# A change to a kernel

A Trainium2 kernel in raw Bass. Each change is traced through the code before it is run; then its result is given, and at the end why.

## The inputs

The reference program's inputs, by name, type and shape:

~~~text
x: float32 [12500, 32]
src: int32 [400000]
dst: int32 [400000]
edge_attr_16: float32 [400000, 16]
edge_attr_32: float32 [400000, 32]
L0_gnn_w1a: float32 [48, 96]
L0_gnn_b1a: float32 [96]
L0_gnn_w1b: float32 [96, 96]
L0_gnn_b1b: float32 [96]
L0_gnn_w2a: float32 [128, 48]
L0_gnn_b2a: float32 [48]
L0_gnn_w2b: float32 [48, 32]
L0_gnn_b2b: float32 [32]
L1_gnn_eps: float32 [1]
~~~

## The kernel

This version passes the check below. Parts that the changes do not touch are left out, as marked.

~~~python
from collections import namedtuple
from contextlib import ExitStack
import concourse.bass as bass
from concourse import mybir
P = 128
WINDOW = 48
WINDOW_SHARE_BITS = 16
WINDOW_SHARE = -(-(1 << WINDOW_SHARE_BITS) // WINDOW)
TILES = 5
CHUNK = TILES * P
SLOTS = 5
ROW_PAD = SLOTS
# ... lines 13 to 24 left out
Pick = namedtuple("Pick", "slot tile row place")
# ... lines 26 to 37 left out
def step_on(turn, steps):
    return Turn(turn.half, turn.offset + steps)
# ... lines 40 to 46 left out
def since(homes, n):
    count = len(homes)
    for back in range(1, count + 1):
        if homes[(n - back) % count] == homes[n]:
            return back
def gnn_kernel(nc, x, src_cols, src_picks, dst_cols, dst_rows, edge16, edge32, w1a, b1a, w1b_t, b1b,
# ... lines 53 to 62 left out
    ITERS = CHUNKS // SLOTS
# ... lines 64 to 76 left out
    AHEAD = 3
# ... lines 78 to 103 left out
    with ExitStack() as ctx:
# ... lines 105 to 160 left out
        bank = [ctx.enter_context(nc.psum_tensor(f"bank{k}", [P, PSUM_COLS], F32)) for k in range(8)]
# ... lines 162 to 201 left out
        def rows_of_batch(picks, b):
            rows = [pick.row for pick in picks if pick.slot in BATCH_SLOTS[b]]
# ... lines 204 to 253 left out
        def segments(blocks):
            for j in range(PIECES):
                piece = piece_blocks(j)
                first, last = max(piece.start, blocks.start), min(piece.stop, blocks.stop)
                if first < last:
                    yield j, slice(first - piece.start, last - piece.start), slice(first - blocks.start, last - blocks.start)
# ... lines 260 to 271 left out
        def subtract_high(engine, blocks, high, p):
            for j, of_piece, of_step in segments(blocks):
                whole_blocks = slice(blocks.start + of_step.start, blocks.start + of_step.stop)
                last = engine.tensor_tensor(piece_of(part_low, j)[:, :, of_piece].rearrange("p f b -> p b f"),
                                            hidden[0:NP, whole_blocks, :], high[:, of_step, :], ALU.subtract)
            last.then_inc(p["split"], 1)
        def copy_high(blocks, high, p):
            for j, of_piece, of_step in segments(blocks):
                last = nc.scalar.copy(piece_of(part_high, j)[:, :, of_piece].rearrange("p f b -> p b f"),
                                      high[:, of_step, :])
            last.then_inc(p["high_copied"], 1)
# ... lines 283 to 575 left out
        def sum_near_windows(layer, scope):
# ... lines 577 to 579 left out
            multiplied = sem("multiplied") if layer == 0 else None
# ... lines 581 to 583 left out
            rectified = sem(f"rectified{layer}")
# ... lines 585 to 588 left out
            PICKS = [len(some) for some in picks]
            ROUND = sum(PICKS)
# ... lines 591 to 598 left out
            picks_copied = sem("picks_copied") if layer == 0 else None
# ... lines 600 to 644 left out
            def batch_hot(b, parity):
                first = PIECES * P * sum(pick.slot < BATCH_SLOTS[b][0] for pick in picks[1])
                rows = rows_of_batch(picks[parity], b)
                return owner_hot[0:NP, first:first + PIECES * P * (rows.stop - rows.start)]
            def pick_hot(pick, j, parity):
                b = BATCH_OF_SLOT[pick.slot]
                hots = batch_hot(b, parity).rearrange("p (j s e) -> p j s e", j=PIECES, e=P)
                return hots[:, j, pick.row - rows_of_batch(picks[parity], b).start, :]
            if layer == 0:
                LOOK, SELECT = 3, 3
                edge_home = [k % 3 for k in range(SLOTS)]
                pick_home = [5 + n % 2 for n in range(ROUND)]
                wide_home = [0, 1, 2, 0, 1] * 2
            else:
                LOOK, SELECT = 2, 1
# ... lines 660 to 671 left out
            placed_home = [n % 2 for n in range(ROUND)]
# ... lines 673 to 676 left out
            def picks_of(k, turn):
                return [n for n, pick in enumerate(picks[odd(turn)]) if pick.slot == k]
            def tiles_in(k, parity):
                return TILES - sum(pick.slot == k for pick in picks[parity])
            def picks_before(turn):
                return before(turn, *PICKS)
            def chunks_before(turn):
                return before(turn, SLOTS, SLOTS)
# ... lines 685 to 688 left out
            def picks_ahead(k, turn):
                if layer == 0:
                    return sum(pick.slot < k - 1 for pick in picks[odd(turn)]) - (k == 0)
                return sum(pick.slot < k for pick in picks[odd(turn)])
            def at(turn, k):
                return step_on(turn, k // SLOTS), k % SLOTS
# ... lines 695 to 711 left out
            FIRST, BEFORE_LAST, LAST = Turn(0, 0), Turn(0, ITERS - 2), Turn(0, ITERS - 1)
            HALVES = (ITERS - 1) // 2
            with nc.Block(no_gpsimd_drain=True) as block:
# ... lines 715 to 735 left out
                        sp.wait_ge(owners_out, ROWS_MOVED)
                        load_owners(0, owner_in, owners_in[0][0])
                    else:
                        sp.wait_ge(hidden_read, 1)
                        load_owners(1, owners_of(Turn(0, 1)), owners_in[1][1])
                    if layer == 0:
                        sp.dma_start(destinations[:, :, :], dst_cols).then_inc(destinations_in, 16)
                        exchange_bounds()
                        sp.dma_start(eps_col[:, :], eps.partition_broadcast(P)).then_inc(late_weights_in, 16)
                        sp.dma_start(bias_self[:, :], b2a.partition_broadcast(P)).then_inc(late_weights_in, 16)
                        for j in range(2):
                            sp.dma_start(w_out[j * R_PAD:j * R_PAD + H2, j, :], w2b).then_inc(late_weights_in, 16)
                            sp.dma_start(w_out[j * R_PAD + H2:j * R_PAD + H2C, j, :],
                                         b2b.unsqueeze(0)).then_inc(late_weights_in, 16)
                    if layer == 0:
                        with sp.Fori(0, ITERS - 1) as i:
                            sp.wait_ge(squares_up, NBATCHES * i + NBATCHES)
                            load_owners(i + 1, owner_in, owners_in[0][0])
                    else:
                        def load_second_next(turn):
                            i = number(turn)
                            sp.wait_ge(squares_up, NBATCHES * i + NBATCHES)
                            load_owners(i + 2, owners_of(turn), owners_in[1][odd(turn)])
                        with sp.Fori(0, HALVES - 1) as half:
                            load_second_next(Turn(half, 0))
                            load_second_next(Turn(half, 1))
                        load_second_next(Turn(0, ITERS - 3))
                    if layer:
                        for part in range(OUT_PARTS):
                            sp.wait_ge(joined, (part + 1) * BATCHES // OUT_PARTS)
                            move_rows(sp, lambda rows: out_view[rows, out_blocks(part), :],
                                      lambda rows: nodes[rows, out_blocks(part), :], stored)
                        sp.wait_ge(stored, ROWS_MOVED * OUT_PARTS)
                @block.gpsimd
                def _(pool):
                    def gathers(k, turn, first=False):
                        if layer == 0:
                            pool.wait_ge(rectified, chunks_before(turn) + (k + 1))
                        elif not first:
                            pool.wait_ge(added, chunks_before(turn) + (k + 1))
                        if not first:
                            if k == 0:
                                pool.wait_ge(indexed, number(turn))
                            pool.wait_ge(pieces_summed, picks_before(turn) + (ROUND + picks_ahead(k, turn)))
                        pool.sem_inc(opened, 1)
                        for t in range(tiles_in(k, odd(turn))):
                            if t == tiles_in(k, odd(turn)) // 2 and not first:
                                pool.wait_ge(halves_summed, picks_before(turn) + (picks_ahead(k, turn) + 1))
                                pool.sem_inc(opened, 1)
                            pool.indirect_dma_start(
                                gathered_rows(k, row)[:, t, :], None, table,
                                bass.IndirectOffsetOnAxis(ap=index(k, odd(turn))[:, t:t + 1], axis=0)
                            ).then_inc(gather_in[k], 16)
                    for k in range(SLOTS):
                        gathers(k, FIRST, first=True)
                    with pool.Fori(0, HALVES) as half:
                        count_ahead(pool, half)
                        for offset in (1, 2):
                            for k in range(SLOTS):
                                gathers(k, Turn(half, offset))
                    if layer:
                        pool.wait_ge(summed, SLOTS * ITERS + SLOTS)
                        for q in range(BATCHES):
                            if by_pool(q):
                                line_up(nc.gpsimd.tensor_copy, pool, q, lined_by_pool)
                @block.tensor
                def _(pe):
                    def sum_pieces(n, turn, early=False):
                        pick, home = picks[odd(turn)][n], place_in_round(n, turn)
                        if n == picks_of(BATCH_SLOTS[BATCH_OF_SLOT[pick.slot]][0], turn)[0]:
                            pe.wait_ge(owners_hot[BATCH_OF_SLOT[pick.slot]], number(turn) + 1)
                        if early or layer and since(pick_home, home) < 6:
                            pe.wait_ge(pieces_placed, picks_before(turn) + (n + ROUND + 1 - since(pick_home, home)))
                        for m, (j, part) in enumerate(products_of_a_pick):
                            rows = piece_of(part, j)
                            last = nc.tensor.matmul(
                                bank[pick_home[home]][:, 0:PITCH * D].rearrange(
                                    "p (f b) -> p f b", b=PITCH)[:, :, 0:rows.shape[2]],
                                pick_hot(pick, j, odd(turn)), rows,
                                start=(m == 0), stop=(m == len(products_of_a_pick) - 1))
# ... lines 816 to 830 stand in the diff
                    def scatter(k, turn):
                        pe.wait_ge(rectified, chunks_before(turn) + (k + SLOTS + 1))
                        pe.wait_ge(hot, chunks_before(turn) + (k + 1))
                        pe.wait_ge(summed, chunks_before(turn) + (k + SLOTS + 1 - len(window_banks)))
                        for t in range(TILES):
                            last = nc.tensor.matmul(bank[window_home(k, turn)][0:summands, 0:WINDOW],
                                                    summand(k, t), onehot[k][:, t, :],
                                                    start=(t == 0), stop=(t == TILES - 1))
                        last.then_inc(windows, 1)
                    def chunks(turn, first=False, last=False):
                        for k in range(SLOTS):
                            if not (last and k + LOOK >= SLOTS):
# ... lines 843 to 848 stand in the diff
                                    turn_pick(n, later)
# ... lines 850 to 858 stand in the diff
                    if layer == 0:
                        pe.sem_inc(multiplied, SLOTS)
                        pe.sem_inc(picks_turned, ROUND)
                        pe.wait_ge(mean_weights_in, 16 * N_MEAN_WEIGHTS)
                        nc.tensor.matmul(bank[window_banks[1]][0:SUMS, 0:H2], w1b_ext_t[0:H1, :], w2a_low[0:H1, :],
                                         start=True, stop=True).then_inc(w_mean_made, 1)
                    for k in range(LOOK):
                        for n in picks_of(k, FIRST):
                            sum_pieces(n, FIRST, early=layer == 0 and n >= 2)
# ... lines 868 to 874 stand in the diff
                    with pe.Fori(0, HALVES - 1) as half:
                        count_ahead(pe, half)
                        chunks(Turn(half, 1))
                        chunks(Turn(half, 2))
                    chunks(BEFORE_LAST)
                    chunks(LAST, last=True)
                    scatter(SLOTS - 1, LAST)
                    if layer:
                        for q in range(BATCHES):
                            if q >= len(bank):
                                pe.wait_ge(joined, q - len(bank) + 1)
                            pe.wait_ge(lined_by_pool if by_pool(q) else lined_by_scalar, lined_count(q))
                            for j in range(BATCH):
                                last = nc.tensor.transpose(bank[q % len(bank)][0:NP, j * P:(j + 1) * P],
                                                           lined_rows(q)[:, j, :], ident[:, :])
                            last.then_inc(turned, 1)
                @block.scalar
                def _(act):
                    def make_hots(b, turn):
                        i, past = number(turn), step_on(turn, -1)
                        used = [n for k in BATCH_SLOTS[b] for n in picks_of(k, past)]
                        if b == 0:
                            wait_for_owners(act, turn)
                        if layer and b < 2:
                            act.wait_ge(pieces_summed, picks_before(past) + (ROUND + used[-1] + 1))
                        whole_batch = batch_hot(b, odd(turn))
                        hots = whole_batch.rearrange("p (j e) -> p j e", j=PIECES)
                        rows = owners_of(turn)[0:NP, rows_of_batch(picks[odd(turn)], b), :].rearrange("p r e -> p (r e)")
                        for j in range(PIECES):
                            last = nc.scalar.activation(hots[:, j, :], rows, ACT.Square,
                                                        bias=minus_piece[0:NP, j:j + 1], scale=1.0)
                        last.then_inc(squares_up, 1)
                        act.wait_ge(squares_up, NBATCHES * i + (b + 1))
                        nc.scalar.activation(whole_batch, whole_batch.bitcast(F32), ACT.Relu, bias=1.0,
                                             scale=-1.0).then_inc(owners_hot[b], 1)
                    def copy_pick(n, turn):
                        slot = picks[odd(turn)][n].slot
                        act.wait_ge(picks_turned, picks_before(turn) + (n + ROUND + 1))
                        nc.scalar.copy(edge_t(slot, odd(turn))[PICK_ROW:P, :], bank[7][PICK_ROW:P, 0:P]
                                       ).then_inc(picks_copied, 1)
                    def rectify(k, turn):
                        if layer:
                            act.wait_ge(rows_split, chunks_before(turn) + (k + 1))
                            nc.scalar.activation(message_parts[:, k, :, 0:2 * D], message[k][:, :, 0:2 * D],
                                                 ACT.Relu).then_inc(rectified, 1)
                        else:
                            act.wait_ge(added, chunks_before(turn) + (k + SLOTS + 1))
                            tiles = tiles_in(k, odd(turn))
                            nc.scalar.activation(message[k][:, TILES - 1, 0:row],
                                                 bank[edge_home[k]][:, (TILES - 1) * H1:TILES * H1], ACT.Relu)
                            nc.scalar.activation(message[k][:, 0:tiles, 0:row], gathered_rows(k, row)[:, 0:tiles, :],
                                                 ACT.Relu).then_inc(rectified, 1)
                    def load_edges(turn):
                        i, slots = number(turn), slots_of(odd(turn))
                        if layer == 0:
                            act.dma_start(edges[0:EDGE_ROWS, slots, 0:P],
                                          edge16[bass.ds(SLOTS * i, SLOTS), :, :].rearrange("k d e -> d k e")
                                          ).then_inc(edge_in, 16)
                        else:
                            act.dma_start(edges[:, slots, :],
                                          edge32[bass.ds(SLOTS * i, SLOTS), :, :, :].rearrange("k p t d -> p k (t d)")
# ... lines 936 to 948 stand in the diff
                                        make_hots(b, step_on(turn, 1))
                    act.sem_inc(rectified, SLOTS)
                    if layer == 0:
                        act.sem_inc(picks_copied, ROUND)
                        make_hots(0, FIRST)
                        make_hots(1, FIRST)
                        act.wait_ge(bounds_ready, 2)
                        nc.scalar.copy(sums[:, SCRATCH_EDGES:SCRATCH_ROWS],
                                       zero_col[:, 0:1].broadcast_to([P, SCRATCH_ROWS - SCRATCH_EDGES])
                                       ).then_inc(cleared_low, 1)
                        for k in range(2):
                            for n in picks_of(k, FIRST):
                                copy_pick(n, FIRST)
                        make_hots(2, FIRST)
                    else:
                        make_hots(0, FIRST)
                        make_hots(1, FIRST)
                        make_hots(2, FIRST)
                    with act.Fori(0, HALVES) as half:
                        count_ahead(act, half)
                        chunks(Turn(half, 0))
                        chunks(Turn(half, 1))
                    chunks(LAST, last=True)
                    if layer:
                        act.wait_ge(summed, SLOTS * ITERS + SLOTS)
                        for q in range(BATCHES):
                            if not by_pool(q):
                                line_up(nc.scalar.copy, act, q, lined_by_scalar)
                @block.vector
                def _(dve):
                    def find_extremes():
                        dve.wait_ge(rows_in, ROWS_MOVED * SLOTS)
                        nc.vector.tensor_reduce(low[0:ITERS, :], by_iter[0:ITERS, :, :], AX.X, ALU.min
                                                ).then_inc(extremes, 1)
                        nc.vector.tensor_reduce(high[0:ITERS, :], by_iter[0:ITERS, :, :], AX.X, ALU.max
                                                ).then_inc(extremes, 1)
                        dve.wait_ge(extremes, 2)
                    def find_bounds():
                        nc.vector.memset(low_i[:, :], 0).then_inc(bound_steps, 1)
                        nc.vector.memset(far_n[:, :], 0).then_inc(bound_steps, 1)
                        dve.wait_ge(bound_steps, 2)
                        nc.vector.tensor_scalar(low_i[0:ITERS, 0:SLOTS], low[0:ITERS, :], 0.0, float(N - 1), ALU.max,
                                                ALU.min).then_inc(bounds_ready, 1)
                        nc.vector.tensor_tensor(far_i[0:ITERS, 0:SLOTS], high[0:ITERS, :], low[0:ITERS, :],
                                                ALU.subtract).then_inc(bound_steps, 1)
                        dve.wait_ge(bound_steps, 3)
                        nc.vector.tensor_scalar(far_i[0:ITERS, 0:SLOTS], far_i[0:ITERS, 0:SLOTS],
                                                float(WINDOW_SHARE), None, ALU.mult).then_inc(bound_steps, 1)
                        dve.wait_ge(bound_steps, 4)
                        nc.vector.tensor_single_scalar(far_n[0:ITERS, 0:SLOTS], far_i[0:ITERS, 0:SLOTS],
                                                       WINDOW_SHARE_BITS, ALU.arith_shift_right
                                                       ).then_inc(bounds_ready, 1)
                    def find_offsets():
                        dve.wait_ge(bounds_in, 48)
                        dve.wait_ge(destinations_in, 16)
                        nc.vector.tensor_tensor(offsets, destinations[:, :, :],
                                                spread(base_all[:, :], TILES, 2), ALU.subtract).then_inc(offset_ready, 1)
                        dve.wait_ge(offset_ready, 1)
                    def finish_preparation():
                        nc.vector.tensor_reduce(far_max[:, :], fars[:, :], AX.X, ALU.max).then_inc(farthest, 1)
                        dve.wait_ge(late_weights_in, 16 * N_LATE_WEIGHTS)
                        nc.vector.tensor_scalar(one_eps[:, :], eps_col[:, :], 1.0, None, ALU.add)
                        nc.vector.tensor_tensor(self_part[0:NP, :, :], self_part[0:NP, :, :],
                                                spread(bias_self[0:NP, :], BLOCKS, 1), ALU.add)
                        dve.wait_ge(farthest, 1)
                        nc.vector.tensor_copy(far_flag[:, :], far_max[:, :])
                    def select(n, turn, early=False):
                        pick, place = picks[odd(turn)][n], place_in_round(n, turn)
                        placed = placed_rows[placed_home[place]]
                        done = picks_before(turn)
                        dve.wait_ge(pieces_summed, done + (n + ROUND + 1))
                        if early:
                            dve.wait_ge(picked, done + (n + ROUND + 1 - since(placed_home, place)))
                        if n == 0:
                            dve.wait_ge(laid_out, 2 * number(turn) + 2)
                        nc.vector.scalar_tensor_tensor(
                            out=placed[:, :, :], in0=spread(window_f[:, 0:PITCH], D, 1),
                            scalar=places_now[:, odd(turn), pick.place:pick.place + 1],
                            in1=bank[pick_home[place]][:, 0:PITCH * D].rearrange("p (f b) -> p f b", f=D),
                            op0=ALU.is_equal, op1=ALU.mult).then_inc(pieces_placed, 1)
                        dve.wait_ge(pieces_placed, done + (n + ROUND + 1))
                        if layer == 0:
                            rows = wide_rows[wide_home[place]][:, PICK_ROW:P]
                        else:
                            rows = gathered_rows(pick.slot, row)[:, pick.tile, :]
# ... lines 1034 to 1038 left out
                    def add_edges(k, turn):
                        counts = [16 * tiles_in(k, parity) for parity in range(2)]
                        dve.wait_ge(gather_in[k], before(turn, *counts) + counts[odd(turn)])
                        if layer == 0:
                            dve.wait_ge(multiplied, chunks_before(turn) + (k + SLOTS + 1))
                            tiles = tiles_in(k, odd(turn))
                            other = bank[edge_home[k]][:, 0:tiles * H1].rearrange("p (t n) -> p t n", n=H1)
                        else:
                            if k == 0:
                                dve.wait_ge(edge_in, 16 * number(turn) + 16)
                            dve.wait_ge(picked, picks_before(turn) + (picks_of(k, turn)[-1] + ROUND + 1))
# ... lines 1050 to 1054 left out
                    def split_rows(k, turn):
                        rows = row_sums(k, turn)
                        high, low_rest = message[k][:, :, 0:D], message[k][:, :, D:2 * D]
                        dve.wait_ge(added, chunks_before(turn) + (k + SLOTS + 1))
# ... lines 1059 to 1061 left out
                        dve.wait_ge(rows_masked, chunks_before(turn) + (k + 1))
# ... lines 1063 to 1068 left out
                    def add_window(k, turn, base):
                        dve.wait_ge(windows, chunks_before(turn) + (k + SLOTS + 1))
                        dve.wait_ge(summed, chunks_before(turn) + (k + SLOTS))
# ... lines 1072 to 1085 left out
                    def chunks(turn, first=False, last=False):
                        skipped = 2 if first else 0
                        bases_now = window_bases(SLOTS * number(turn) - 2 + skipped, SLOTS - skipped)
                        if not last:
                            next_indices(step_on(turn, 1))
                            lay_out(step_on(turn, 1))
                        for k in range(SLOTS):
                            earlier, slot = at(turn, k - 2)
# ... lines 1094 to 1098 left out
                            if closes:
                                add_window(slot, earlier, base)
                            mark(k, turn)
                            if not (last and k + SELECT >= SLOTS):
                                later, slot = at(turn, k + SELECT)
                                for n in picks_of(slot, later):
                                    select(n, later)
# ... lines 1106 to 1109 left out
                    dve.sem_inc(pieces_placed, ROUND)
                    dve.sem_inc(picked, ROUND)
# ... lines 1112 to 1124 left out
                    lay_out(FIRST)
                    for k in range(SELECT):
                        for n in picks_of(k, FIRST):
                            select(n, FIRST, early=n >= 2)
                    if layer == 0:
                        dve.wait_ge(cleared_low, 1)
                    chunks(FIRST, first=True)
# ... lines 1132 to 1138 left out
                    chunks(LAST, last=True)
# ... lines 1140 to 1155 left out
        def sum_far_windows(layer):
# ... lines 1157 to 1159 left out
            near = [TILES - sum(pick.slot == k for pick in LAYER_PICKS[0][0]) for k in range(SLOTS)]
# ... lines 1161 to 1213 left out
            def add_window(base, w):
                with nc.Block() as block:
# ... lines 1216 to 1228 left out
                    def _(pe):
                        pe.wait_ge(hot, 1)
                        for t in range(TILES):
                            last = nc.tensor.matmul(bank[3][0:width, 0:WINDOW], message[0][:, t, 0:width],
                                                    far_onehot[:, t, :], start=(t == 0), stop=(t == TILES - 1))
                        last.then_inc(window, 1)
                clear(moved, hot, window)
            some = nc.values_load(far_flag[0:1, 0:1], min_val=0, max_val=N)
            with nc.If(some > 0):
                with nc.Fori(0, ITERS) as i:
                    for k in range(SLOTS):
                        chunk_messages(i, k)
                        base = nc.values_load(bases[0:1, bass.ds(ROW_PAD * i + k, 1)], min_val=0, max_val=N - 1)
                        last = nc.values_load(fars[0:1, bass.ds(ROW_PAD * i + k, 1)], min_val=0,
                                              max_val=(N - 1) // WINDOW)
                        with nc.Fori(1, last + 1) as w:
# ... lines 1245 to 1252 left out
        def update_nodes(scope):
            inverse = sb("inverse", [P, 2, BATCH], scope=scope)
            update = sb("update", [P, AHEAD, BATCH, R_PAD], scope=scope)
# ... lines 1256 to 1285 left out
            TURN, OUTPUT = AHEAD, AHEAD + 2
            def blocks(q):
                return slice(q * BATCH, (q + 1) * BATCH)
            with nc.Block(no_gpsimd_drain=True) as block:
                @block.tensor
                def _(pe):
                    def mean(q):
# ... lines 1293 to 1295 left out
                        for j in range(BATCH):
                            last = nc.tensor.matmul(bank[q % AHEAD][0:NP, j * P:(j + 1) * P],
                                                    lined_sums[0:SUMS, q % LINED, j, :], w_mean[0:SUMS, :],
                                                    start=True, stop=True)
                        last.then_inc(means, 1)
                    def turn(q):
# ... lines 1302 to 1306 left out
                        for j in range(PAIRS):
                            last = nc.tensor.transpose(
# ... lines 1309 to 1311 left out
                        last.then_inc(turned, 1)
# ... lines 1313 to 1315 left out
                    for q in range(BATCHES):
# ... lines 1317 to 1321 left out
                        for j in range(PAIRS):
                            last = nc.tensor.matmul(bank[OUTPUT + q % 2][0:NP, j * P:(j + 1) * P],
# ... lines 1324 to 1326 left out
                        last.then_inc(outputs, 1)
# ... lines 1328 to 1330 left out
                def _(act):
                    def rectify(q):
                        act.wait_ge(shifted, q + 1)
                        nc.scalar.activation(update[0:NP, q % AHEAD, :, 0:H2], update[0:NP, q % AHEAD, :, 0:H2],
                                             ACT.Relu).then_inc(updates, 1)
# ... lines 1336 to 1344 left out
                    rectify(0)
                    for q in range(BATCHES):
                        if q + 1 < BATCHES:
                            rectify(q + 1)
# ... lines 1349 to 1486 left out
~~~

## The check

Each version is built for the chip and then run in the instruction-level simulator with its race detector on. The run must end, and the outputs must be finite and agree with the reference within bounds. A version can fail by a data race, a semaphore race, a deadlock, NaN or inf, wrong values, a read of memory that it has not written, or a refusal by the build. The simulator fills memory that was never written with NaN and refuses most reads of bytes that still belong to an earlier tile. The race detector takes semaphore waits and drains, with what follows from them, as order. Queue order serves between TensorE's matmuls and transposes, except in the row-tile case below; on another engine it does not order a compute instruction's write after an earlier compute instruction's read, whatever the distance. It also counts as data races, when nothing orders them, two engines on one PSUM bank and 32-partition quadrant, reads included; two matmuls from different row tiles of one tiling mode into one bank and quadrant; and two Pool instructions in which different Q7 cores both read or both write the same 16 partitions, the cores being counted from each operand's start partition. A wait on an engine's compute instruction covers its earlier compute instructions. Most reads of SBUF or PSUM bytes last written under another tensor's name are refused, padding included.

## Change 1, to the kernel above

~~~diff
--- before.py
+++ after.py
@@ -816,15 +816,17 @@
                             if m == len(products_of_a_pick) // 2 - 1:
                                 last.then_inc(halves_summed, 1)
                         last.then_inc(pieces_summed, 1)
-                    def turn_pick(n, turn):
+                    def turn_pick(n, turn, early=False):
                         pe.wait_ge(picked, picks_before(turn) + (n + ROUND + 1))
-                        pe.wait_ge(picks_copied, picks_before(turn) + (n + ROUND))
+                        if early:
+                            pe.wait_ge(picks_copied, picks_before(turn) + (n + ROUND))
                         nc.tensor.transpose(bank[7][:, 0:P], wide_rows[wide_home[place_in_round(n, turn)]][:, :],
                                             ident[:, :]).then_inc(picks_turned, 1)
                     def edge_products(k, turn):
                         if k == 0:
                             pe.wait_ge(edge_in, 16 * number(turn) + 16)
                         pe.wait_ge(picks_copied, picks_before(turn) + (picks_of(k, turn)[0] + ROUND + 1))
+                        pe.wait_ge(rectified, chunks_before(turn) + (k + SLOTS + 1 - since(edge_home, k)))
                         nc.tensor.matmul(bank[edge_home[k]][:, 0:TILES * H1], edge_t(k, odd(turn)),
                                          w_edge[:, :, :].rearrange("p t n -> p (t n)"),
                                          start=True, stop=True).then_inc(multiplied, 1)
@@ -843,6 +845,9 @@
                                 later, slot = at(turn, k + LOOK)
                                 for n in picks_of(slot, later):
                                     sum_pieces(n, later)
+                            if layer == 0 and not (last and k + 1 >= SLOTS):
+                                later, slot = at(turn, k + 1)
+                                edge_products(slot, later)
                             if layer == 0 and not (last and k + 2 >= SLOTS):
                                 later, slot = at(turn, k + 2)
                                 for n in picks_of(slot, later):
@@ -850,9 +855,6 @@
                             if not (first and k == 0):
                                 earlier, slot = at(turn, k - 1)
                                 scatter(slot, earlier)
-                            if layer == 0 and not (last and k + 1 >= SLOTS):
-                                later, slot = at(turn, k + 1)
-                                edge_products(slot, later)
                     pe.sem_inc(windows, SLOTS)
                     pe.wait_ge(ramps_ready, (layer + 1) * len(ramp))
                     pe.sem_inc(pieces_summed, ROUND)
@@ -868,7 +870,7 @@
                     if layer == 0:
                         for k in range(2):
                             for n in picks_of(k, FIRST):
-                                turn_pick(n, FIRST)
+                                turn_pick(n, FIRST, early=True)
                         edge_products(0, FIRST)
                         pe.wait_ge(w_mean_copied, 1)
                     chunks(FIRST, first=True)
@@ -936,13 +938,13 @@
                                           ).then_inc(edge_in, 16)
                     def chunks(turn, last=False):
                         for k in range(SLOTS):
-                            rectify(k, turn)
-                            if k == 0 and not last:
-                                load_edges(step_on(turn, 1))
                             if layer == 0 and not (last and k + 2 >= SLOTS):
                                 later, slot = at(turn, k + 2)
                                 for n in picks_of(slot, later):
                                     copy_pick(n, later)
+                            rectify(k, turn)
+                            if k == 0 and not last:
+                                load_edges(step_on(turn, 1))
                             if not last:
                                 for b in range(NBATCHES):
                                     if GEN_STEP[b] == k:
~~~

### Trace

1. The hunks, in order.
   - `turn_pick`: the `picks_copied` wait now applies only with `early=True` (bank 7).
   - `edge_products`: gains a wait on `rectified` (banks `edge_home`, 0 to 2).
   - PE `chunks`: `edge_products(k+1)` moves from after `scatter(k-1)` to before `turn_pick(k+2)`.
   - PE prologue: its two `turn_pick` calls pass `early=True`.
   - ACT `chunks`: `copy_pick(k+2)` moves ahead of `rectify(k)` and `load_edges`.

2. Picks per slot in layer 0. `wide_home = [0, 1, 2, 0, 1] * 2` has ten entries, one per place of a round. `edge_t(slot, ...)[PICK_ROW:P, :]` holds one pick, and `edge_products` waits only on `picks_of(k, turn)[0]`. All three fit one pick per slot, PICKS = 5, 5 and ROUND = 10.

3. Can the transpose of pick n overwrite bank 7 while ACT still copies pick n-1?
   - Prologue: turn 0 waits `picks_copied` ≥ 10, met by `act.sem_inc(picks_copied, ROUND)`. Turn 1 waits ≥ 11, which is copy 0. `edge_products(0)` also waits 11.
   - Step 0: `edge_products(1)` waits 1 + 10 + 1 = 12, so copy 1 is done; only then is `turn_pick(2)` issued. The removed wait was n + ROUND = 12, the same value.
   - Middle, k = 3: `edge_products(4)` waits for copy 4, then pick 0 of the next turn is turned. At k = 4 the edge product of next-turn slot 0 waits copy 0, then pick 1 is turned.
   - Last turn: k = 3 issues edge products and no transpose.

   The wait inside `edge_products`, now placed just before `turn_pick`, replaces the dropped one.

4. Is the new `rectified` threshold right? `since` over [0,1,2,0,1] gives 2, 2, 5, 3, 3. `rectify` of chunk c brings the count to c + 6, with the initial `SLOTS` included.
   - Slot 0 of the first turn waits 4 and slot 1 waits 5, both met by the initial 5.
   - Slot 2 waits 3.
   - Slot 3 waits 6, which is chunk 0, the last user of bank 0. Slot 4 waits 7, chunk 1, bank 1.
   - Next-turn slot 0 waits 5 + 4 = 9, chunk 3, bank 0.

   Each names the previous user of its bank. `rectify` waits on `added`, which DVE increments for its read of the same bank, so the matmul is behind both readers. Consecutive chunks use different banks, so the product of chunk k+1 never writes the bank ACT reads for chunk k. The increments come in order from ACT alone, so nothing ambiguous arises.

5. Does the new order close a cycle?
   - PE step k: `edge_products(k+1)` needs copy k+1 (ACT step k-1) and at latest rectify k-1 (ACT step k-1). `turn_pick(k+2)` needs picked k+2, from DVE step k-1 as `SELECT` is 3.
   - ACT step k: copy k+2 needs PE step k; rectify k then needs added k, whose product was issued at PE step k-1.
   - DVE step k: `add_window(k-2)` needs `scatter(k-2)` from PE step k-1; `select(k+3)` needs `sum_pieces(k+3)`, first in PE step k.
   - `make_hots` stays behind the copy in its step, as before.

   Every edge goes to an earlier step or an earlier place in the same one. The call of `add_edges` lies in left-out lines; for chunk k or k+1 at step k the argument holds.

6. `multiplied` used to cover more. Formerly the product for chunk k followed `turn_pick(k+1)` and `scatter(k-2)`; now it precedes both. Which DVE write relied on that?
   - `select(k+3)` writes `wide_rows`. Its nearest previous user is two back for slots 0 and 1: next-turn slot 0 (k = 2) reuses home 0 of pick 3, turned at PE step 1.
   - `add_window(0)` at DVE step 2 stands before the select and waits `windows` for `scatter(0)`, which follows `turn_pick(3)` on PE. Next-turn slot 1 at k = 3 follows `add_window(1)`, hence `turn_pick(4)`.
   - First turn, k = 0 and 1: the homes of picks 0 and 1 were turned before `edge_products(0)`, whose `multiplied` `add_edges(0)` awaits, if that call precedes in the left-out lines.

   The Trainium skill's PSUM page says matmuls start and complete in program order, so the later scatter covers the transpose. `closes` itself is left out.

7. Banks 5 and 6: `sum_pieces(k+3)` overwrites the bank of pick k+1. `turn_pick(k+1)` waited `picked` at step k-1, before it. That wait is kept.

8. ACT writes. `copy_pick` into `edge_t` follows `picks_turned`, long after the product two turns back. `load_edges` for the next turn still follows `rectify(0)`, behind this turn's `multiplied` for slot 0, hence behind all products of the turn before. `rectify(k)` writes `message[k]` after `added`, which follows this turn's `multiplied` and hence last turn's scatter. `make_hots` still follows the copy, so its cover of `sum_pieces` is unchanged.

9. Nothing fails in the printed lines. The riskiest new access is the unguarded bank 7 transpose, closed by the `picks_copied` wait in the preceding `edge_products`; next is the `wide_rows` reuse, closed by `add_window`'s `windows` wait. The forecast is a pass, with the left-out lines of DVE `chunks` as the remaining doubt.

Verdict before the run: it passes the check (chance of passing: 87 in 100).

### Result

The version passed the check. It also gave the right result on a Trainium2 chip.

## Why change 1 passed

A near version failed with a data race:

~~~text
PsumBankConflict: PSUM bank conflict (core 0): PE WRITE(bank0) and the earlier Activation READ(bank0) both use PSUM bank 0, partitions 0-31, and nothing orders them: the earlier instruction is Activation instruction #150 and engine PE is only synchronized with Activation instructions through #149.
Prior Instruction I-2137 : ACT Activation wait:S[added0]>=R[Activation_tmp_2017] out=[dt.float32@messages_set+1843:[[2425, 128], [1, 96]]] in=[dt.float32@bank0_set+384:[[512, 128], [1, 96]], 0, 1, 0] func=ActivationFunctionType.Relu 
[cut]
~~~

From that version to this one:

~~~diff
--- before.py
+++ after.py
@@ -827,4 +827,5 @@
                             pe.wait_ge(edge_in, 16 * number(turn) + 16)
                         pe.wait_ge(picks_copied, picks_before(turn) + (picks_of(k, turn)[0] + ROUND + 1))
+                        pe.wait_ge(rectified, chunks_before(turn) + (k + SLOTS + 1 - since(edge_home, k)))
                         nc.tensor.matmul(bank[edge_home[k]][:, 0:TILES * H1], edge_t(k, odd(turn)),
                                          w_edge[:, :, :].rearrange("p t n -> p (t n)"),
~~~

The moved `edge_products` could most easily have broken on its PSUM bank. With `edge_home` = [0, 1, 2, 0, 1], slots 0 and 1 reuse the bank of the chunk two back; the other slots reuse it three or five back.

In the passing kernel two things covered the two-back read. `edge_products(k+1)` stood after `scatter(k-1)`, whose `rectified` wait names chunk k-1. Its `picks_copied` wait also named a copy that ACT issued after `rectify(k-1)`. The change puts the product ahead of that scatter and `copy_pick(k+2)` ahead of `rectify(k)`, so both covers go.

The new `pe.wait_ge(rectified, ...  - since(edge_home, k))` replaces them: slot 0 of the second turn waits 5 + 0 + 5 + 1 - 2 = 9, the count that `rectify` of chunk 3, the last bank 0 user, brings.

The near version lacks that line. Its message names a PE write of bank 0 and the ACT Relu read at offset 384, #150, with PE ordered only through #149. The pair fits slot 0 after slot 3, and #149 is likely the `copy_pick` now just before that `rectify`.

The rule is in the message and the Trainium skill's PSUM page: two engines on one bank and quadrant need an order. The near version on a chip: not run.

The trace in hindsight. The forecast was right. Step 4 decided it: it recounted `since` as 2, 2, 5, 3, 3 gave first-turn thresholds 4, 5 and 3, which the initial 5 meets, and matched 6, 7 and 9 to the `rectify` that last read the bank; all recount correctly. Step 9 ranks bank 7 first, while the near run shows bank 0 to be the access that fails without its line; step 4 had closed it. The trace never set down that moving `copy_pick` ahead of `rectify` also removed cover. Step 2's one pick per slot is inferred, and step 6 rests on left-out lines of DVE `chunks`; the pass settles for the simulator that no race or deadlock arises there.

To carry over. When a matmul moves ahead of an instruction whose wait also covered its bank's previous reader, find that reader by the bank's reuse distance and check that a remaining wait names it. When the reader's engine is reordered too, recheck which of its instructions an existing wait still covers.
